# A change to a kernel

A Trainium2 kernel in Tile for eight cores. Each change is traced through the code before it is run; then its result is given, and at the end why.

## The inputs

From the reference program:

~~~python
kernel_name = 'mk_metaformer_d1_conv_nchw384_r4_bbacc4'
~~~

The reference program's inputs, by name, type and shape, before any split over the cores:

~~~text
x: bfloat16 [4, 96, 56, 56]
L0_conv_xl: bfloat16 [1]
L0_conv_qkv_w: bfloat16 [288, 96]
L0_conv_proj_w: bfloat16 [96, 96]
L0_conv_proj_b: bfloat16 [96]
L0_ffn_gate_w: bfloat16 [96, 4]
L0_ffn_gate_b: bfloat16 [4]
L0_ffn_w1: bfloat16 [4, 96, 384]
L0_ffn_b1: bfloat16 [4, 384]
L0_ffn_w2: bfloat16 [4, 384, 96]
L0_ffn_b2: bfloat16 [4, 96]
~~~

## The kernel

This version passes the check below.

~~~python
import numpy as np
import ml_dtypes
import concourse.bass as bass
import concourse.tile as tile
from concourse import mybir
from concourse.libnrt import PhysicalAddress, ArmIdentity
from concourse.replica_groups import get_dma_mask_from_physical
F32 = mybir.dt.float32
BF16 = mybir.dt.bfloat16
ALU = mybir.AluOpType
ACT = mybir.ActivationFunctionType
AX = mybir.AxisListType
C = 96
NT = 14
P = 112
NW = 49
WARM = (6, 3, 14, 0, 10, 8, 0, 3, 3, 2)
def input_shard_spec():
    return {"x": (("core_a", "core_b"), None, "hbm", None)}
def _consts():
    cols = {}
    parts = []
    off = 0
    def add(name, a):
        nonlocal off
        full = np.zeros((128, a.shape[1]), np.float32)
        full[: a.shape[0]] = a
        cols[name] = (off, off + a.shape[1], a.shape[0])
        off += a.shape[1]
        parts.append(full)
    add("c96", 96.0 * np.eye(96) - 1.0)
    add("ident", np.eye(128))
    add("ones", np.ones((128, 1)))
    p = np.arange(P)
    j = (p % 56) // 8
    k = np.arange(27) % 9
    ok = (k[None, :] >= j[:, None]) & (k[None, :] <= j[:, None] + 2)
    add("p7", (j[:, None] == np.arange(7)[None, :]) / 64.0)
    cols["early"] = (0, off, 128)
    hd = np.arange(96) // 12
    add("hm", (hd[:, None] == np.arange(8)[None, :]).astype(np.float32))
    add("dg", (np.arange(52)[:, None] // 4 == np.arange(13)[None, :]).astype(np.float32))
    add("mask", np.tile(np.where(ok, 0.0, -1e30), (1, 14)))
    g = np.zeros((6, 9))
    g[1:6, 1:8] = 1
    add("ing", g.reshape(1, 54))
    return np.concatenate(parts, 1).astype(ml_dtypes.bfloat16), cols
def kernel(tc, ins, outs):
    nc = tc.nc
    out = outs[0]
    arr, cols = _consts()
    NCC = arr.shape[1]
    ctab = nc.inline_tensor(arr, name="consttab")
    x_d = ins["x"][0].rearrange("c h w -> c (h w)")
    by_logical = {ArmIdentity(q, n=128).logical: ArmIdentity(q, n=128).pa for q in range(128)}
    with tc.sbuf_pool(name="sb", bufs=1) as sb, tc.psum_pool(name="ps", bufs=1) as ps, (
        tc.manual_schedule(
            engines={
                mybir.EngineType.PE, mybir.EngineType.Activation, mybir.EngineType.DVE
            }
        )
    ):
        nc.scalar.preload_act_table_set("natural_log_exp_and_others")
        def bank(b, name, shape, dt=F32):
            return ps.tile(shape, dt, name=name, offset=2048 * b)
        wz = sb.tile([128, 512], BF16, name="wz")
        nc.vector.memset(wz[:], 0.0)
        def warm(n, cols=512, b=7):
            w = bank(b, "warm", [128, 512])
            for _ in range(n):
                nc.tensor.matmul(
                    w[:, 0:cols], wz[:, 0:128], wz[:, 0:cols], start=True, stop=True
                )
        warm(7)
        XN = sb.tile([C, 1568], BF16, name="XN")
        cst = sb.tile([128, NCC], BF16, name="cst")
        ne = cols["early"][1]
        nc.sync.dma_start(out=XN[:, 0:784], in_=x_d[:, 0:784])
        nc.scalar.dma_start(out=XN[:, 784:], in_=x_d[:, 784:])
        nc.sync.dma_start(out=cst[:, :ne], in_=ctab[:, 0:ne])
        nc.scalar.dma_start(out=cst[:, ne:], in_=ctab[:, ne:])
        def cc(name, rows=None):
            a, b, r = cols[name]
            return cst[: (rows or r), a:b]
        qkvw = sb.tile([C, 3, C], BF16, name="qkvw")
        qv = ins["L0_conv_qkv_w"].rearrange("(h s d) c -> s h d c", s=3, d=12)
        pw = sb.tile([C, C], BF16, name="pw")
        gwt = sb.tile([C, 4], BF16, name="gwt")
        pbt = sb.tile([C, 1], BF16, name="pbt")
        gbt = sb.tile([128, 4], BF16, name="gbt")
        nc.sync.dma_start(out=gwt[:], in_=ins["L0_ffn_gate_w"][:, :])
        for s in range(3):
            nc.sync.dma_start(out=qkvw[:, s, :], in_=qv[s])
        nc.sync.dma_start(out=pw[:], in_=ins["L0_conv_proj_w"][:, :])
        nc.sync.dma_start(out=pbt[:], in_=ins["L0_conv_proj_b"].rearrange("(c o) -> c o", o=1))
        nc.sync.dma_start(
            out=gbt[:],
            in_=ins["L0_ffn_gate_b"].rearrange("(o e) -> o e", o=1).broadcast_to([128, 4]),
        )
        W1 = sb.tile([C + 1, 4, 384], BF16, name="W1")
        nc.sync.dma_start(out=W1[0:C], in_=ins["L0_ffn_w1"].rearrange("e d h -> d e h"))
        nc.sync.dma_start(
            out=W1[C : C + 1], in_=ins["L0_ffn_b1"].rearrange("(o e) h -> o e h", o=1)
        )
        W2 = sb.tile([128, 4, 3, C], BF16, name="W2")
        for e in range(4):
            nc.sync.dma_start(
                out=W2[:, e], in_=ins["L0_ffn_w2"][e].rearrange("(k p) d -> p k d", p=128)
            )
        B2 = sb.tile([52, C], BF16, name="B2")
        nc.sync.dma_start(
            out=B2[:], in_=ins["L0_ffn_b2"][:, :].unsqueeze(0).broadcast_to([13, 4, C])
        )
        pid_sp = nc.sync.partition_id()
        pid_dve = nc.vector.partition_id()
        half = pid_dve % 2
        other = (pid_dve + 1) % 2
        def const(name, v):
            t = sb.tile([128, 1], F32, name=name)
            nc.vector.memset(t[:], v)
            return t
        eps1 = const("eps1", 1e-6)
        eps2 = const("eps2", 1e-5)
        sfp = sb.tile([C, 6, 9], BF16, name="sfp")
        nc.vector.memset(sfp[:], 0.0)
        XO = sb.tile([C, 1664], BF16, name="XO")
        AT = sb.tile([54, 1664], BF16, name="AT")
        sq2 = sb.tile([C, 1664], BF16, name="sq2")
        TT = sb.tile([C + 1, 1568], BF16, name="TT")
        for t in (XO, AT, sq2):
            nc.gpsimd.memset(t[:, 1568:], 0.0)
        Sown = sb.tile([C, 7, 2, 7], F32, name="Sown")
        nc.gpsimd.memset(Sown[:], 0.0)
        Srec = sb.tile([C, 7, 2, 7], F32, name="Srec")
        nc.gpsimd.memset(Srec[:, 0:2], 0.0)
        igt = sb.tile([C, 105], BF16, name="igt")
        nc.gpsimd.memset(igt[:, 104:105], 1.0)
        qm = sb.tile([C, 9, 36], BF16, name="qm")
        nc.gpsimd.memset(qm[:], 0.0)
        aT = sb.tile([NW, 8, 6, 9], BF16, name="aT")
        nc.gpsimd.memset(aT[:], 0.0)
        Ad = sb.tile([P, 4 * 225], BF16, name="Ad")
        nc.gpsimd.memset(Ad[:], 0.0)
        nc.gpsimd.tensor_copy(igt[:, 0:96], cc("ident")[:C, :C])
        nc.gpsimd.memset(TT[C : C + 1, :], 1.0)
        Wvm = sb.tile([C, 8, C], BF16, name="Wvm")
        nc.gpsimd.tensor_tensor(
            Wvm[:],
            qkvw[:, 2, :].unsqueeze(1).broadcast_to([C, 8, C]),
            cc("hm").unsqueeze(2).broadcast_to([C, 8, C]),
            ALU.mult,
        )
        def swap(recv, pairs):
            with tc.collective(
                replica_groups=[list(range(8))], shared_outs=[recv], sems=1,
                alternate_barrier_sems=True,
            ) as col:
                (sem,) = col.sems
                for arm in tc.SwitchCoreId([mybir.EngineType.Pool], n=128):
                    rank = arm.logical % 8
                    peer = by_logical[arm.logical - rank + (rank ^ 1)]
                    for to, of in pairs:
                        col.remote_dma(
                            to, of, remote_sem=sem, pid=peer.pnc, routing_id=peer.rid,
                            dma_engine_mask=get_dma_mask_from_physical(
                                arm.pa.phys, peer.phys
                            ),
                        )
                    n = bin(get_dma_mask_from_physical(peer.phys, arm.pa.phys)).count("1")
                    col.wait_inc(sem, n * len(pairs), acquire=[recv])
        GR = ((0, 448), (448, 896), (896, 1344), (1344, 1568))
        offs = (half * 1120, half * 224 + 448, other * 672 + 224, other * 1344)
        for (a, b), off in zip(GR, offs):
            nc.vector.tensor_copy(XO[:, a:b], XN[:, bass.ds(off, b - a)])
        xcs = sb.tile([P, NT, 97], BF16, name="xcs")
        rs = sb.tile([P, NT], F32, name="rs")
        lnv = sb.tile([P, NT], F32, name="lnv")
        prs = sb.tile([P, NT, 7], BF16, name="prs")
        pss = bank(5, "pss", [P, NT])
        psf = bank(6, "psf", [C, 28])
        def tiles(q):
            return range(4 * q, min(4 * q + 4, NT))
        def ssum(q, sq):
            for t, i in enumerate(tiles(q)):
                nc.tensor.matmul(
                    pss[:, i : i + 1], sq[:, t * P : (t + 1) * P], cc("ones")[:C, :],
                    start=True, stop=True,
                )
        sqs = []
        for q, (a, b) in enumerate(GR):
            n = (b - a) // P
            pxc = bank(q % 3, "pxc", [C, 512])[:, 0 : b - a]
            pxt = bank(3 + q % 2, "pxt", [P, 512])[:, 0 : 96 * n].rearrange(
                "p (t c) -> p t c", c=96
            )
            nc.tensor.matmul(pxc, cc("c96", C), XO[:, a:b], start=True, stop=True)
            for t, i in enumerate(tiles(q)):
                nc.tensor.matmul(
                    pxt[:, t, :], XO[:, i * P : (i + 1) * P], cc("c96", C),
                    start=True, stop=True,
                )
            sq = sb.tile([C, 448], BF16, name="sq", tag="sq", bufs=4)
            nc.scalar.activation(sq[:, : b - a], pxc, ACT.Square, scale=1.0 / 96.0)
            nc.vector.tensor_scalar(
                xcs[:, 4 * q : 4 * q + n, 0:96], pxt, 1.0 / 96.0, None, ALU.mult
            )
            if q:
                ssum(q - 1, sqs[-1])
            sqs.append(sq)
        pgc = bank(1, "pgc", [C, 4])
        nc.tensor.matmul(pgc[:], cc("c96", C), gwt[:], start=True, stop=True)
        psw = bank(2, "psw", [C, 2, C])
        for s in range(2):
            nc.tensor.matmul(
                psw[:, s, :], qkvw[:, s, :], cc("ident")[:C, :C], start=True, stop=True
            )
        ssum(3, sqs[3])
        nc.scalar.activation(lnv[:], pss[:], ACT.Ln, bias=eps1[:P], scale=1.0 / 96.0)
        nc.scalar.activation(rs[:], lnv[:], ACT.Exp, scale=-0.5)
        nc.scalar.activation(xcs[:, :, 96:97], lnv[:].unsqueeze(2), ACT.Exp, scale=0.5)
        nc.scalar.copy(igt[:, 96:100], pgc[:])
        wT = sb.tile([C, 2, C], BF16, name="wT")
        nc.scalar.copy(wT[:], psw[:])
        warm(WARM[0], 256)
        nc.vector.tensor_tensor(
            prs[:],
            cc("p7", P).unsqueeze(1).broadcast_to([P, NT, 7]),
            rs[:].unsqueeze(2).broadcast_to([P, NT, 7]),
            ALU.mult,
        )
        for q in (3, 2, 1, 0):
            for i in tiles(q):
                nc.tensor.matmul(
                    psf[:, 7 * q : 7 * q + 7], xcs[:, i, 0:96], prs[:, i, :],
                    start=(i == 12), stop=True, skip_group_check=True,
                )
        sfs = sb.tile([C, 2, 7], F32, name="sfs")
        sfr = sb.tile([C, 2, 7], F32, name="sfr")
        nc.vector.tensor_copy(sfs[:], psf[:, 14:28].rearrange("c (a b) -> c a b", b=7))
        swap(sfr[:], [(sfr[:], sfs[:])])
        nc.vector.tensor_copy(
            sfp[:, 1:4, 1:8], psf[:, 0:21].rearrange("c (a b) -> c a b", b=7)
        )
        nc.vector.tensor_tensor(igt[:, 100:104], pgc[:], igt[:, 96:100], ALU.subtract)
        rss = sb.tile([P, NT], F32, name="rss")
        nc.vector.tensor_scalar(rss[:], rs[:], float(C) ** -0.5, None, ALU.mult)
        WV = sb.tile([C, 8, 105], BF16, name="WV")
        warm(WARM[1], 256)
        NE = 105
        psp = bank(0, "psp", [C, NE])
        nc.tensor.matmul(psp[:], pw[:], igt[:], start=True, stop=True)
        psb = bank(1, "psb", [1, NE])
        nc.tensor.matmul(psb[:], pbt[:], igt[:], start=True, stop=True)
        pT = sb.tile([C, NE], BF16, name="pT")
        nc.scalar.copy(pT[:], psp[:])
        pbe = sb.tile([1, NE], BF16, name="pbe")
        nc.scalar.copy(pbe[:], psb[:])
        nc.vector.tensor_tensor(sfp[:, 4, 1:8], sfs[:, 1, :], sfr[:, 1, :], ALU.add)
        nc.vector.tensor_copy(sfp[:, 5, 1:8], sfr[:, 0, :])
        warm(WARM[9], 256)
        E = sb.tile([P, NT, 27], F32, name="E")
        sm = sb.tile([P, NT], F32, name="sm")
        rsum = sb.tile([P, NT], F32, name="rsum")
        Ars = sb.tile([P, NT, 27], BF16, name="Ars")
        w = sb.tile([P, NT], F32, name="w")
        mx = sb.tile([P, NT], F32, name="mx")
        HG = ((0, 7), (7, 14))
        pls = []
        for g, (t0, t1) in enumerate(HG):
            n = t1 - t0
            pl = bank(3 + g, "pl", [P, 512])[:, 0 : 27 * n]
            nc.tensor.matmul(
                pl, cc("ident")[:P, :P], cc("mask", P)[:, 0 : 27 * n],
                start=True, stop=True, skip_group_check=True,
            )
            pl3 = pl.rearrange("p (t k) -> p t k", k=27)
            for i in range(t0, t1):
                q = i // 4
                nc.tensor.matmul(
                    pl3[:, i - t0, :],
                    XO[:, i * P : (i + 1) * P],
                    sfp[:, q : q + 3, :].rearrange("c a b -> c (a b)"),
                    start=False, stop=True, skip_group_check=True,
                )
            pls.append(pl3)
        pwvs = []
        for g in range(2):
            pwv = bank((2, 0)[g], "pwv", [C, 4, NE])
            for h in range(4):
                nc.tensor.matmul(
                    pwv[:, h, :], Wvm[:, 4 * g + h, :], pT[:], start=True, stop=True
                )
            pwvs.append(pwv)
        warm(WARM[2], 256)
        d = sb.tile([P, NT, 27], F32, name="d")
        def b27(a):
            return a.unsqueeze(2).broadcast_to([P, 7, 27])
        for g, (t0, t1) in enumerate(HG):
            gs = slice(t0, t1)
            nc.vector.tensor_reduce(mx[:, gs], pls[g], AX.X, ALU.max)
            nc.vector.tensor_tensor(d[:, gs, :], pls[g], b27(mx[:, gs]), ALU.subtract)
            nc.vector.tensor_tensor(d[:, gs, :], d[:, gs, :], b27(rss[:, gs]), ALU.mult)
            nc.scalar.activation(E[:, gs, :], d[:, gs, :], ACT.Exp)
        g0, g1 = (slice(a, b) for a, b in HG)
        nc.vector.tensor_reduce(sm[:, g0], E[:, g0, :], AX.X, ALU.add)
        nc.vector.reciprocal(rsum[:, g0], sm[:, g0])
        nc.vector.tensor_reduce(sm[:, g1], E[:, g1, :], AX.X, ALU.add)
        nc.vector.tensor_tensor(w[:, g0], rsum[:, g0], rs[:, g0], ALU.mult)
        nc.vector.reciprocal(rsum[:, g1], sm[:, g1])
        nc.vector.tensor_tensor(Ars[:, g0, :], E[:, g0, :], b27(w[:, g0]), ALU.mult)
        nc.vector.tensor_tensor(w[:, g1], rsum[:, g1], rs[:, g1], ALU.mult)
        nc.vector.tensor_tensor(Ars[:, g1, :], E[:, g1, :], b27(w[:, g1]), ALU.mult)
        pSA = bank(5, "pSA", [C, 2, 64])
        for g, (t0, t1) in enumerate(HG):
            for v in range(2):
                for i in range(t0, t1):
                    q = i // 4
                    lhs = xcs[:, i, 0:96] if v == 0 else xcs[:, i, 96:97].broadcast_to([P, C])
                    nc.tensor.matmul(
                        pSA[:, v, 9 * q : 9 * q + 27], lhs, Ars[:, i, :],
                        start=(i == 0 and v == 0), stop=True, skip_group_check=True,
                    )
        for g in range(2):
            nc.scalar.copy(WV[:, 4 * g : 4 * g + 4, :], pwvs[g][:])
        band = Ad[:].rearrange("p (q y) -> p q y", y=225)[:, :, 0:216].rearrange(
            "p q (t k) -> p q t k", k=54
        )[:, :, :, 0:27]
        nc.vector.tensor_tensor(
            band[:, 0:3],
            E[:, 0:12, :].rearrange("p (q t) k -> p q t k", t=4),
            rsum[:, 0:12].rearrange("p (q t) -> p q t", t=4)
            .unsqueeze(3).broadcast_to([P, 3, 4, 27]),
            ALU.mult,
        )
        nc.vector.tensor_tensor(
            band[:, 3, 0:2],
            E[:, 12:14, :],
            rsum[:, 12:14].unsqueeze(2).broadcast_to([P, 2, 27]),
            ALU.mult,
        )
        inner = (
            pSA[:, :, 0:54].rearrange("c v (a b) -> c a v b", b=9)[:, 1:6, :, 1:8]
        )
        Ssend = sb.tile([C, 5, 2, 7], F32, name="Ssend")
        nc.vector.tensor_copy(Ssend[:, ::-1], inner)
        swap(Srec[:, 2:7], [(Srec[:, 2:7], Ssend[:])])
        nc.scalar.copy(Sown[:, 0:5, 0, :], inner[:, :, 0, :])
        nc.scalar.activation(Sown[:, 0:5, 1, :], inner[:, :, 1, :], ACT.Copy, bias=1e-12)
        B2blk = sb.tile([52, 13, C], BF16, name="B2blk")
        nc.gpsimd.tensor_tensor(
            B2blk[:],
            B2[:].unsqueeze(1).broadcast_to([52, 13, C]),
            cc("dg").unsqueeze(2).broadcast_to([52, 13, C]),
            ALU.mult,
        )
        for g in range(2):
            ptr = bank((6, 0)[g], "ptr", [54, 784], BF16)
            for t in range(7):
                i = 7 * g + t
                nc.tensor.transpose(
                    ptr[:, t * P : t * P + P], Ad[:, 54 * i : 54 * i + 54], cc("ident")[:P, :P]
                )
            if g == 0:
                nc.scalar.copy(AT[:, 0:784], ptr[:])
            else:
                nc.vector.tensor_copy(AT[:, 784:1568], ptr[:])
        warm(WARM[4], 256)
        St = sb.tile([C, 7, 2, 7], F32, name="St")
        nc.vector.tensor_tensor(St[:], Sown[:], Srec[:], ALU.add)
        ra = sb.tile([C, 7, 7], F32, name="ra")
        nc.vector.reciprocal(ra[:], St[:, :, 1, :])
        sft = sb.tile([C, 7, 7], BF16, name="sft")
        nc.vector.tensor_tensor(sft[:], St[:, :, 0, :], ra[:], ALU.mult)
        sfl = sft[:].rearrange("c a b -> c (a b)")
        pq = bank(1, "pq", [C, 35])
        pk = bank(2, "pk", [C, NW])
        nc.tensor.matmul(pq[:], wT[:, 0, :], sfl[:, 0:35], start=True, stop=True)
        nc.tensor.matmul(pk[:], wT[:, 1, :], sfl, start=True, stop=True)
        nc.vector.scalar_tensor_tensor(
            qm[:, 0:8, 0:35],
            pq[:].unsqueeze(1).broadcast_to([C, 8, 35]),
            12.0 ** -0.5,
            cc("hm").unsqueeze(2).broadcast_to([C, 8, 35]),
            ALU.mult, ALU.mult,
        )
        kb = sb.tile([C, NW], BF16, name="kb")
        nc.scalar.copy(kb[:], pk[:])
        VP8 = sb.tile([NW, 8, NE], BF16, name="VP8")
        for g in range(2):
            pvp = bank((3, 4)[g], "pvp", [NW, 4, NE])
            nc.tensor.matmul(
                pvp[:].rearrange("n h o -> n (h o)"), sfl,
                WV[:, 4 * g : 4 * g + 4, :].rearrange("c h o -> c (h o)"),
                start=True, stop=True,
            )
            nc.scalar.copy(VP8[:, 4 * g : 4 * g + 4, :], pvp[:])
        G = 108
        plg = bank(5, "plg", [G, 3, NW])
        for i in range(3):
            nc.tensor.matmul(
                plg[:, i, :], qm[:, 3 * i : 3 * i + 3, :].rearrange("c a b -> c (a b)"), kb[:],
                start=True, stop=True,
            )
        NTK = 13
        LCH = ((0, 512), (512, 1024), (1024, 1536), (1536, 1568))
        CH = ((0, 512), (512, 1024), (1024, 1344), (1344, 1568))
        TL = [(128 * t, 128) for t in range(10)] + [(1280, 64), (1344, 128), (1472, 96)]
        CT = ((0, 4), (4, 8), (8, 11), (11, 13))
        L = [bank((1, 2, 0)[k], f"L{k}", [C, 512]) for k in range(3)]
        sx = bank(6, "sx", [128, 512])
        pg = sx[:, 0:104].rearrange("p (t g) -> p t g", g=8)
        pxd = sx[:C, 128:160]
        pxs = [L[0][:], L[1][:], L[2][:], pxd]
        for k in range(3):
            a, b = LCH[k]
            nc.tensor.matmul(pxs[k], cc("c96", C), XO[:, a:b], start=True, stop=False)
        for t, (a, n) in enumerate(TL):
            nc.tensor.matmul(
                pg[:, t, :], XO[:, a : a + 128], igt[:, 96:104],
                start=(t == 0), stop=True, skip_group_check=True,
            )
        nc.tensor.matmul(
            pxd, cc("c96", C), XO[:, 1536:1568], start=False, stop=True, skip_group_check=True
        )
        warm(WARM[5], 256)
        amx = sb.tile([G, 3], F32, name="amx")
        nc.vector.tensor_reduce(amx[:], plg[:], AX.X, ALU.max, negate=True)
        ae = sb.tile([G, 3, NW], F32, name="ae")
        asm = sb.tile([G, 3], F32, name="asm")
        for i in range(3):
            nc.scalar.activation(
                ae[:, i, :], plg[:, i, :], ACT.Exp, bias=amx[:, i : i + 1],
                accum_out=asm[:, i : i + 1],
            )
        nc.vector.reciprocal(asm[:], asm[:])
        at = sb.tile([G, 3, NW], BF16, name="at")
        nc.vector.tensor_tensor(
            at[:], ae[:], asm[:].unsqueeze(2).broadcast_to([G, 3, NW]), ALU.mult
        )
        patA = bank(3, "patA", [NW, 2, G], BF16)
        patB = bank(4, "patB", [NW, G], BF16)
        for i in range(2):
            nc.tensor.transpose(patA[:, i, :], at[:, i, :], cc("ident")[:G, :G])
        nc.tensor.transpose(patB[:], at[:, 2, :], cc("ident")[:G, :G])
        def heads(a, n):
            return a.rearrange("n (h m) -> n h m", m=36)[:, 0:n, 0:35].rearrange(
                "n h (a b) -> n h a b", b=7
            )
        nc.vector.tensor_copy(
            aT[:, 0:6, 1:6, 1:8], heads(patA[:].rearrange("n g m -> n (g m)"), 6)
        )
        nc.scalar.copy(aT[:, 6:8, 1:6, 1:8], heads(patB[:], 2))
        ppo = bank(5, "ppo", [54, NE])
        nc.tensor.matmul(ppo[:], cc("ing"), pbe[:], start=True, stop=False)
        warm(WARM[6], 256)
        for h in (6, 7, 0, 1, 2, 3, 4, 5):
            nc.tensor.matmul(
                ppo[:], aT[:, h].rearrange("n a b -> n (a b)"), VP8[:, h, :],
                start=False, stop=(h == 5),
            )
        warm(WARM[7], 256)
        poc = sb.tile([54, C], BF16, name="poc")
        nc.vector.tensor_scalar(
            poc[:], ppo[:, 0:96], 96.0, ppo[:, 104:105], ALU.mult, ALU.subtract
        )
        po = sb.tile([54, NE], BF16, name="po")
        nc.scalar.copy(po[:], ppo[:])
        for k in (1, 0, 2):
            a, b = LCH[k]
            nc.tensor.matmul(pxs[k], poc[:], AT[:, a:b], start=False, stop=True)
        nc.tensor.matmul(
            pxd, poc[:], AT[:, 1536:1568], start=False, stop=True, skip_group_check=True
        )
        for t, (a, n) in enumerate(TL):
            nc.tensor.matmul(
                pg[:, t, :], AT[:, a : a + 128], po[:, 96:104],
                start=False, stop=True, skip_group_check=True,
            )
        x2c = sb.tile([C, 1568], BF16, name="x2c")
        def center(k):
            a, b = LCH[k]
            nc.vector.tensor_scalar(x2c[:, a:b], pxs[k], 1.0 / 96.0, None, ALU.mult)
        for k in (0, 2, 3):
            a, b = LCH[k]
            nc.scalar.activation(sq2[:, a:b], pxs[k], ACT.Square, scale=1.0 / 96.0)
        center(1)
        nc.vector.tensor_tensor(sq2[:, 512:1024], x2c[:, 512:1024], x2c[:, 512:1024], ALU.mult)
        center(0)
        center(3)
        px5 = bank(5, "px5", [128, 512])
        warm(6, 256)
        pss2 = px5[:, 0:NTK]
        for t in (0, 1, 2, 3, 4, 5, 6, 7, 8, 9, 10, 11, 12):
            a = TL[t][0]
            nc.tensor.matmul(
                pss2[:, t : t + 1], sq2[:, a : a + 128], cc("ones")[:C, :],
                start=True, stop=True,
            )
        ln2 = sb.tile([128, NTK], F32, name="ln2")
        nc.scalar.activation(ln2[:], pss2, ACT.Ln, bias=eps2[:], scale=1.0 / 96.0)
        rsb = sb.tile([128, NTK], BF16, name="rsb")
        nc.scalar.activation(rsb[:], ln2[:], ACT.Exp, scale=-0.5)
        rsn = sb.tile([128, NTK], F32, name="rsn")
        nc.scalar.activation(rsn[:], ln2[:], ACT.Exp, scale=-0.5)
        prb = [bank((3, 4, 7)[k], f"prb{k}", [C, 512]) for k in range(3)]
        prb.append(px5[:C, 64:96])
        warm(WARM[8], 256)
        for t, (a, n) in enumerate(TL):
            for k, (la, lb) in enumerate(LCH):
                lo, hi = max(a, la), min(a + n, lb)
                if lo < hi:
                    nc.tensor.matmul(
                        prb[k][:, lo - la : hi - la],
                        rsb[:, t : t + 1].broadcast_to([128, C]),
                        cc("ident")[:, lo - a : hi - a], start=True, stop=True,
                    )
        def t4(name):
            return sb.tile([128, NTK, 4], F32, name=name)
        def b14(a):
            return a.unsqueeze(2).broadcast_to([128, NTK, 4])
        def norm(k):
            a, b = LCH[k]
            nc.vector.tensor_tensor(TT[0:C, a:b], prb[k][:, : b - a], x2c[:, a:b], ALU.mult)
        g0 = t4("g0")
        nc.vector.tensor_copy(g0[:], pg[:, :, 0:4])
        center(2)
        g1 = t4("g1")
        nc.vector.tensor_tensor(g1[:], pg[:, :, 4:8], g0[:], ALU.add)
        nc.vector.scalar_tensor_tensor(
            g1[:], g1[:], 1.0 / 96.0, b14(rsn[:]), ALU.mult, ALU.mult
        )
        nc.vector.tensor_tensor(
            g1[:], g1[:], gbt[:].unsqueeze(1).broadcast_to([128, NTK, 4]), ALU.add
        )
        gm = sb.tile([128, NTK], F32, name="gm")
        nc.vector.tensor_reduce(gm[:], g1[:], AX.X, ALU.max)
        nc.vector.tensor_tensor(g1[:], g1[:], b14(gm[:]), ALU.subtract)
        norm(0)
        ge = t4("ge")
        nc.scalar.activation(ge[:], g1[:], ACT.Exp)
        M = t4("M")
        MT = sb.tile([52, 128], BF16, name="MT")
        g2 = t4("g2")
        nc.vector.tensor_scalar(g2[:], g1[:], 0.0, -1e30, ALU.is_ge, ALU.mult)
        nc.vector.tensor_tensor(g2[:], g2[:], g1[:], ALU.add)
        norm(1)
        nc.vector.tensor_reduce(gm[:], g2[:], AX.X, ALU.max)
        nc.vector.tensor_tensor(g2[:], g1[:], b14(gm[:]), ALU.is_ge)
        gz = sb.tile([128, NTK], F32, name="gz")
        nc.vector.tensor_reduce(gz[:], ge[:], AX.X, ALU.add)
        nc.vector.tensor_tensor(g2[:], g2[:], ge[:], ALU.mult)
        gs2 = sb.tile([128, NTK], F32, name="gs2")
        nc.vector.tensor_reduce(gs2[:], g2[:], AX.X, ALU.add)
        norm(3)
        nc.vector.scalar_tensor_tensor(gs2[:], gz[:], 1e-9, gs2[:], ALU.mult, ALU.add)
        nc.vector.reciprocal(gs2[:], gs2[:])
        nc.vector.tensor_tensor(M[:], g2[:], b14(gs2[:]), ALU.mult)
        norm(2)
        Mb = sb.tile([128, NTK, 4], BF16, name="Mb")
        nc.vector.tensor_copy(Mb[:], M[:])
        warm(0, 256)
        land = sb.tile([C, 8, 1344], BF16, name="land")
        land3 = sb.tile([C, 4, 2, 224], BF16, name="land3")
        osb = sb.tile([C, 1568], BF16, name="osb")
        small = [0]
        def sbank(name, shape, dt=F32):
            small[0] ^= 1
            return bank(6 + small[0], name, shape, dt)
        def gate_bias():
            pmt = sbank("pmt", [52, 128], BF16)
            nc.tensor.transpose(pmt[:], Mb[:].rearrange("p t e -> p (t e)"), cc("ident"))
            nc.vector.tensor_copy(MT[:], pmt[:])
        acc = {}
        def first_half(i, k, e):
            a, b = CH[k]
            n = b - a
            big = bank(3 * (i % 2), "big", [128, 3, 512])
            for j in range(3):
                nc.tensor.matmul(
                    big[:, j, 0:n], W1[:, e, j * 128 : (j + 1) * 128], TT[:, a:b],
                    start=True, stop=True,
                )
            h = sb.tile([128, 3, 512], BF16, name="h", tag="h", bufs=3)
            nc.scalar.activation(h[:, :, 0:n], big[:, :, 0:n], ACT.Gelu)
            return h
        def second_half(k, e, h):
            if e == 0:
                acc[k] = (
                    sb.tile([128, 4, C], F32, name="acc", tag="acc", bufs=2),
                    sb.tile([128, 4, C], BF16, name="accb", tag="accb", bufs=2),
                )
            ac, acb = acc[k]
            py = sbank("py", [128, 4, C])
            t0, t1 = CT[k]
            for t in range(t0, t1):
                a, m = TL[t]
                c0 = a - CH[k][0]
                for j in range(3):
                    nc.tensor.matmul(
                        py[:m, t - t0, :], h[:, j, c0 : c0 + m], W2[:, e, j, :],
                        start=(j == 0), stop=(j == 2),
                    )
            for t in range(t0, t1):
                m = TL[t][1]
                u = t - t0
                gcol = M[:m, t, e : e + 1]
                if e == 0:
                    nc.vector.tensor_scalar(ac[:m, u, :], py[:m, u, :], gcol, None, ALU.mult)
                else:
                    dst = acb if e == 3 else ac
                    nc.vector.scalar_tensor_tensor(
                        dst[:m, u, :], py[:m, u, :], gcol, ac[:m, u, :], ALU.mult, ALU.add
                    )
        def finish(k):
            a, b = CH[k]
            acb = acc[k][1]
            pf = sbank("pf", [C, 512])
            t0, t1 = CT[k]
            nc.tensor.matmul(
                pf[:, : b - a], po[:, 0:96], AT[:, a:b], start=True, stop=True,
                skip_group_check=True,
            )
            for t in range(t0, t1):
                m = TL[t][1]
                c0 = TL[t][0] - a
                nc.tensor.matmul(
                    pf[:, c0 : c0 + m], B2blk[:, t, :], MT[:, :m],
                    start=False, stop=True, skip_group_check=True,
                )
            for t in range(t0, t1):
                m = TL[t][1]
                c0 = TL[t][0] - a
                nc.tensor.matmul(
                    pf[:, c0 : c0 + m], acb[:m, t - t0, :], cc("ident")[:m, :m],
                    start=False, stop=True, skip_group_check=True,
                )
            nc.vector.tensor_tensor(osb[:, a:b], pf[:, : b - a], XO[:, a:b], ALU.add)
        steps = [(k, e) for k in range(4) for e in range(4)]
        hs = {}
        for i, (k, e) in enumerate(steps):
            hs[i] = first_half(i, k, e)
            if i >= 1:
                second_half(*steps[i - 1], hs[i - 1])
            if i == 2:
                gate_bias()
            if i >= 2 and steps[i - 2][1] == 3:
                finish(steps[i - 2][0])
        second_half(*steps[-1], hs[15])
        finish(3)
        with tc.collective(
            replica_groups=[list(range(8))], shared_outs=[land[:], land3[:]], sems=4
        ) as col:
            sems = col.sems
            for arm in tc.SwitchCoreId([mybir.EngineType.Pool], n=128):
                rank = arm.logical % 8
                base = arm.logical - rank
                dst = by_logical[base]
                if rank == 0:
                    col.wait_entry_barrier(synchronizes=[land[:], land3[:]])
                for g, (a, b) in enumerate(GR):
                    to = land[:, rank, a:b] if g < 3 else land3[:, rank // 2, rank % 2, :]
                    if rank == 0:
                        nc.gpsimd.tensor_copy(to, osb[:, a:b])
                        tot = sum(
                            bin(get_dma_mask_from_physical(
                                by_logical[base + q].phys, dst.phys)).count("1")
                            for q in range(1, 8)
                        )
                        col.wait_inc(
                            sems[g], tot, acquire=[land[:, :, a:b] if g < 3 else land3[:]]
                        )
                    else:
                        mask = get_dma_mask_from_physical(arm.pa.phys, dst.phys)
                        col.remote_dma(
                            to, osb[:, a:b],
                            remote_sem=sems[g], pid=dst.pnc, routing_id=dst.rid,
                            dma_engine_mask=mask,
                        )
            o = out.rearrange("i c h w -> c i (h w)")
            lv = land[:].rearrange("c (i h) t -> c i h t", h=2)
            for g, (a, b) in enumerate(GR[:3]):
                for hh in range(2):
                    d = a if hh == 0 else 3136 - b
                    nc.sync.dma_start(
                        out=o[:, :, d : d + b - a], in_=lv[:, :, hh, a:b], cond=(pid_sp == 0)
                    )
            nc.sync.dma_start(
                out=o[:, :, 1344:1792], in_=land3[:].rearrange("c i h t -> c i (h t)"),
                cond=(pid_sp == 0),
            )
~~~

## The check

Each version is built for the chip and then run in the instruction-level simulator with its race detector on. The run must end, and the outputs must be finite and agree with the reference within bounds. A version can fail by a data race, a semaphore race, a deadlock, NaN or inf, wrong values, a read of memory that it has not written, or a refusal by the build. The simulator fills memory that was never written with NaN and refuses most reads of bytes that still belong to an earlier tile. Tile gives a tile its slot at its first write; tiles of one tag take their slots in the order in which the code first writes them, while other ready work may be reordered; a deadlock over slots is found when the kernel is built.

## Change 1, to the kernel above

~~~diff
--- before.py
+++ after.py
@@ -14,7 +14,7 @@
 NT = 14
 P = 112
 NW = 49
-WARM = (6, 3, 14, 0, 10, 8, 0, 3, 3, 2)
+WARM = (5, 3, 12, 0, 5, 6, 0, 2, 3, 2)
 def input_shard_spec():
     return {"x": (("core_a", "core_b"), None, "hbm", None)}
 def _consts():
@@ -107,9 +107,10 @@
             nc.sync.dma_start(
                 out=W2[:, e], in_=ins["L0_ffn_w2"][e].rearrange("(k p) d -> p k d", p=128)
             )
-        B2 = sb.tile([52, C], BF16, name="B2")
+        B2 = sb.tile([65, C], BF16, name="B2")
+        nc.gpsimd.memset(B2[32:65, :], 0.0)
         nc.sync.dma_start(
-            out=B2[:], in_=ins["L0_ffn_b2"][:, :].unsqueeze(0).broadcast_to([13, 4, C])
+            out=B2[:52], in_=ins["L0_ffn_b2"][:, :].unsqueeze(0).broadcast_to([13, 4, C])
         )
         pid_sp = nc.sync.partition_id()
         pid_dve = nc.vector.partition_id()
@@ -124,11 +125,13 @@
         sfp = sb.tile([C, 6, 9], BF16, name="sfp")
         nc.vector.memset(sfp[:], 0.0)
         XO = sb.tile([C, 1664], BF16, name="XO")
-        AT = sb.tile([54, 1664], BF16, name="AT")
+        AT = sb.tile([65, 1664], BF16, name="AT")
         sq2 = sb.tile([C, 1664], BF16, name="sq2")
         TT = sb.tile([C + 1, 1568], BF16, name="TT")
-        for t in (XO, AT, sq2):
+        for t in (XO, sq2):
             nc.gpsimd.memset(t[:, 1568:], 0.0)
+        xcs = sb.tile([P, NT, 128], BF16, name="xcs")
+        sq1 = sb.tile([C, 1600], BF16, name="sq1")
         Sown = sb.tile([C, 7, 2, 7], F32, name="Sown")
         nc.gpsimd.memset(Sown[:], 0.0)
         Srec = sb.tile([C, 7, 2, 7], F32, name="Srec")
@@ -141,6 +144,15 @@
         nc.gpsimd.memset(aT[:], 0.0)
         Ad = sb.tile([P, 4 * 225], BF16, name="Ad")
         nc.gpsimd.memset(Ad[:], 0.0)
+        po = sb.tile([65, 105], BF16, name="po")
+        poc = sb.tile([65, C], BF16, name="poc")
+        MT = sb.tile([65, 128], BF16, name="MT")
+        for t in (po, poc, MT):
+            nc.gpsimd.memset(t[32:65, :], 0.0)
+        nc.gpsimd.memset(AT[:, 1568:], 0.0)
+        nc.gpsimd.memset(AT[32:65, 0:1568], 0.0)
+        nc.gpsimd.memset(xcs[:, :, 97:128], 0.0)
+        nc.gpsimd.memset(sq1[:, 1568:], 0.0)
         nc.gpsimd.tensor_copy(igt[:, 0:96], cc("ident")[:C, :C])
         nc.gpsimd.memset(TT[C : C + 1, :], 1.0)
         Wvm = sb.tile([C, 8, C], BF16, name="Wvm")
@@ -172,41 +184,38 @@
         offs = (half * 1120, half * 224 + 448, other * 672 + 224, other * 1344)
         for (a, b), off in zip(GR, offs):
             nc.vector.tensor_copy(XO[:, a:b], XN[:, bass.ds(off, b - a)])
-        xcs = sb.tile([P, NT, 97], BF16, name="xcs")
         rs = sb.tile([P, NT], F32, name="rs")
         lnv = sb.tile([P, NT], F32, name="lnv")
         prs = sb.tile([P, NT, 7], BF16, name="prs")
-        pss = bank(5, "pss", [P, NT])
-        psf = bank(6, "psf", [C, 28])
+        pss = bank(5, "pss", [128, NT])
+        psf = bank(6, "psf", [128, 28])
         def tiles(q):
             return range(4 * q, min(4 * q + 4, NT))
-        def ssum(q, sq):
-            for t, i in enumerate(tiles(q)):
-                nc.tensor.matmul(
-                    pss[:, i : i + 1], sq[:, t * P : (t + 1) * P], cc("ones")[:C, :],
+        def ssum(q):
+            for i in tiles(q):
+                nc.tensor.matmul(
+                    pss[:, i : i + 1], sq1[:, i * P : i * P + 128], cc("ones")[:C, :],
                     start=True, stop=True,
                 )
-        sqs = []
         for q, (a, b) in enumerate(GR):
             n = (b - a) // P
             pxc = bank(q % 3, "pxc", [C, 512])[:, 0 : b - a]
-            pxt = bank(3 + q % 2, "pxt", [P, 512])[:, 0 : 96 * n].rearrange(
+            pxt = bank(3 + q % 2, "pxt", [128, 512])[:, 0 : 96 * n].rearrange(
                 "p (t c) -> p t c", c=96
             )
             nc.tensor.matmul(pxc, cc("c96", C), XO[:, a:b], start=True, stop=True)
             for t, i in enumerate(tiles(q)):
                 nc.tensor.matmul(
-                    pxt[:, t, :], XO[:, i * P : (i + 1) * P], cc("c96", C),
+                    pxt[:, t, :], XO[:, i * P : i * P + 128], cc("c96", C),
                     start=True, stop=True,
                 )
-            sq = sb.tile([C, 448], BF16, name="sq", tag="sq", bufs=4)
-            nc.scalar.activation(sq[:, : b - a], pxc, ACT.Square, scale=1.0 / 96.0)
+            nc.scalar.activation(sq1[:, a:b], pxc, ACT.Square, scale=1.0 / 96.0)
             nc.vector.tensor_scalar(
-                xcs[:, 4 * q : 4 * q + n, 0:96], pxt, 1.0 / 96.0, None, ALU.mult
-            )
-            if q:
-                ssum(q - 1, sqs[-1])
-            sqs.append(sq)
+                xcs[:, 4 * q : 4 * q + n, 0:96], pxt[:P], 1.0 / 96.0, None, ALU.mult
+            )
+            if q > 1:
+                ssum(q - 2)
+        ssum(2)
         pgc = bank(1, "pgc", [C, 4])
         nc.tensor.matmul(pgc[:], cc("c96", C), gwt[:], start=True, stop=True)
         psw = bank(2, "psw", [C, 2, C])
@@ -214,8 +223,8 @@
             nc.tensor.matmul(
                 psw[:, s, :], qkvw[:, s, :], cc("ident")[:C, :C], start=True, stop=True
             )
-        ssum(3, sqs[3])
-        nc.scalar.activation(lnv[:], pss[:], ACT.Ln, bias=eps1[:P], scale=1.0 / 96.0)
+        ssum(3)
+        nc.scalar.activation(lnv[:], pss[:P], ACT.Ln, bias=eps1[:P], scale=1.0 / 96.0)
         nc.scalar.activation(rs[:], lnv[:], ACT.Exp, scale=-0.5)
         nc.scalar.activation(xcs[:, :, 96:97], lnv[:].unsqueeze(2), ACT.Exp, scale=0.5)
         nc.scalar.copy(igt[:, 96:100], pgc[:])
@@ -231,15 +240,15 @@
         for q in (3, 2, 1, 0):
             for i in tiles(q):
                 nc.tensor.matmul(
-                    psf[:, 7 * q : 7 * q + 7], xcs[:, i, 0:96], prs[:, i, :],
+                    psf[:, 7 * q : 7 * q + 7], xcs[:, i, :], prs[:, i, :],
                     start=(i == 12), stop=True, skip_group_check=True,
                 )
         sfs = sb.tile([C, 2, 7], F32, name="sfs")
         sfr = sb.tile([C, 2, 7], F32, name="sfr")
-        nc.vector.tensor_copy(sfs[:], psf[:, 14:28].rearrange("c (a b) -> c a b", b=7))
+        nc.vector.tensor_copy(sfs[:], psf[:C, 14:28].rearrange("c (a b) -> c a b", b=7))
         swap(sfr[:], [(sfr[:], sfs[:])])
         nc.vector.tensor_copy(
-            sfp[:, 1:4, 1:8], psf[:, 0:21].rearrange("c (a b) -> c a b", b=7)
+            sfp[:, 1:4, 1:8], psf[:C, 0:21].rearrange("c (a b) -> c a b", b=7)
         )
         nc.vector.tensor_tensor(igt[:, 100:104], pgc[:], igt[:, 96:100], ALU.subtract)
         rss = sb.tile([P, NT], F32, name="rss")
@@ -268,9 +277,9 @@
         pls = []
         for g, (t0, t1) in enumerate(HG):
             n = t1 - t0
-            pl = bank(3 + g, "pl", [P, 512])[:, 0 : 27 * n]
-            nc.tensor.matmul(
-                pl, cc("ident")[:P, :P], cc("mask", P)[:, 0 : 27 * n],
+            pl = bank(3 + g, "pl", [128, 512])[:, 0 : 27 * n]
+            nc.tensor.matmul(
+                pl, cc("ident")[:P, :], cc("mask", P)[:, 0 : 27 * n],
                 start=True, stop=True, skip_group_check=True,
             )
             pl3 = pl.rearrange("p (t k) -> p t k", k=27)
@@ -278,11 +287,11 @@
                 q = i // 4
                 nc.tensor.matmul(
                     pl3[:, i - t0, :],
-                    XO[:, i * P : (i + 1) * P],
+                    XO[:, i * P : i * P + 128],
                     sfp[:, q : q + 3, :].rearrange("c a b -> c (a b)"),
                     start=False, stop=True, skip_group_check=True,
                 )
-            pls.append(pl3)
+            pls.append(pl3[:P])
         pwvs = []
         for g in range(2):
             pwv = bank((2, 0)[g], "pwv", [C, 4, NE])
@@ -295,13 +304,14 @@
         d = sb.tile([P, NT, 27], F32, name="d")
         def b27(a):
             return a.unsqueeze(2).broadcast_to([P, 7, 27])
-        for g, (t0, t1) in enumerate(HG):
-            gs = slice(t0, t1)
-            nc.vector.tensor_reduce(mx[:, gs], pls[g], AX.X, ALU.max)
-            nc.vector.tensor_tensor(d[:, gs, :], pls[g], b27(mx[:, gs]), ALU.subtract)
+        g0, g1 = (slice(a, b) for a, b in HG)
+        for gs, pl3 in zip((g0, g1), pls):
+            nc.vector.tensor_reduce(mx[:, gs], pl3, AX.X, ALU.max)
+        for gs, pl3 in zip((g0, g1), pls):
+            nc.vector.tensor_tensor(d[:, gs, :], pl3, b27(mx[:, gs]), ALU.subtract)
+        for gs in (g0, g1):
             nc.vector.tensor_tensor(d[:, gs, :], d[:, gs, :], b27(rss[:, gs]), ALU.mult)
             nc.scalar.activation(E[:, gs, :], d[:, gs, :], ACT.Exp)
-        g0, g1 = (slice(a, b) for a, b in HG)
         nc.vector.tensor_reduce(sm[:, g0], E[:, g0, :], AX.X, ALU.add)
         nc.vector.reciprocal(rsum[:, g0], sm[:, g0])
         nc.vector.tensor_reduce(sm[:, g1], E[:, g1, :], AX.X, ALU.add)
@@ -310,12 +320,12 @@
         nc.vector.tensor_tensor(Ars[:, g0, :], E[:, g0, :], b27(w[:, g0]), ALU.mult)
         nc.vector.tensor_tensor(w[:, g1], rsum[:, g1], rs[:, g1], ALU.mult)
         nc.vector.tensor_tensor(Ars[:, g1, :], E[:, g1, :], b27(w[:, g1]), ALU.mult)
-        pSA = bank(5, "pSA", [C, 2, 64])
+        pSA = bank(5, "pSA", [128, 2, 64])
         for g, (t0, t1) in enumerate(HG):
             for v in range(2):
                 for i in range(t0, t1):
                     q = i // 4
-                    lhs = xcs[:, i, 0:96] if v == 0 else xcs[:, i, 96:97].broadcast_to([P, C])
+                    lhs = xcs[:, i, :] if v == 0 else xcs[:, i, 96:97].broadcast_to([P, 128])
                     nc.tensor.matmul(
                         pSA[:, v, 9 * q : 9 * q + 27], lhs, Ars[:, i, :],
                         start=(i == 0 and v == 0), stop=True, skip_group_check=True,
@@ -339,18 +349,18 @@
             ALU.mult,
         )
         inner = (
-            pSA[:, :, 0:54].rearrange("c v (a b) -> c a v b", b=9)[:, 1:6, :, 1:8]
+            pSA[:C, :, 0:54].rearrange("c v (a b) -> c a v b", b=9)[:, 1:6, :, 1:8]
         )
         Ssend = sb.tile([C, 5, 2, 7], F32, name="Ssend")
         nc.vector.tensor_copy(Ssend[:, ::-1], inner)
         swap(Srec[:, 2:7], [(Srec[:, 2:7], Ssend[:])])
         nc.scalar.copy(Sown[:, 0:5, 0, :], inner[:, :, 0, :])
         nc.scalar.activation(Sown[:, 0:5, 1, :], inner[:, :, 1, :], ACT.Copy, bias=1e-12)
-        B2blk = sb.tile([52, 13, C], BF16, name="B2blk")
+        B2blk = sb.tile([65, 13, C], BF16, name="B2blk")
         nc.gpsimd.tensor_tensor(
             B2blk[:],
-            B2[:].unsqueeze(1).broadcast_to([52, 13, C]),
-            cc("dg").unsqueeze(2).broadcast_to([52, 13, C]),
+            B2[:].unsqueeze(1).broadcast_to([65, 13, C]),
+            cc("dg", 65).unsqueeze(2).broadcast_to([65, 13, C]),
             ALU.mult,
         )
         for g in range(2):
@@ -360,10 +370,7 @@
                 nc.tensor.transpose(
                     ptr[:, t * P : t * P + P], Ad[:, 54 * i : 54 * i + 54], cc("ident")[:P, :P]
                 )
-            if g == 0:
-                nc.scalar.copy(AT[:, 0:784], ptr[:])
-            else:
-                nc.vector.tensor_copy(AT[:, 784:1568], ptr[:])
+            nc.scalar.copy(AT[:54, 784 * g : 784 * g + 784], ptr[:])
         warm(WARM[4], 256)
         St = sb.tile([C, 7, 2, 7], F32, name="St")
         nc.vector.tensor_tensor(St[:], Sown[:], Srec[:], ALU.add)
@@ -459,12 +466,10 @@
                 start=False, stop=(h == 5),
             )
         warm(WARM[7], 256)
-        poc = sb.tile([54, C], BF16, name="poc")
         nc.vector.tensor_scalar(
-            poc[:], ppo[:, 0:96], 96.0, ppo[:, 104:105], ALU.mult, ALU.subtract
-        )
-        po = sb.tile([54, NE], BF16, name="po")
-        nc.scalar.copy(po[:], ppo[:])
+            poc[:54], ppo[:, 0:96], 96.0, ppo[:, 104:105], ALU.mult, ALU.subtract
+        )
+        nc.scalar.copy(po[:54], ppo[:])
         for k in (1, 0, 2):
             a, b = LCH[k]
             nc.tensor.matmul(pxs[k], poc[:], AT[:, a:b], start=False, stop=True)
@@ -488,7 +493,7 @@
         center(0)
         center(3)
         px5 = bank(5, "px5", [128, 512])
-        warm(6, 256)
+        warm(5, 256)
         pss2 = px5[:, 0:NTK]
         for t in (0, 1, 2, 3, 4, 5, 6, 7, 8, 9, 10, 11, 12):
             a = TL[t][0]
@@ -536,10 +541,10 @@
         nc.vector.tensor_reduce(gm[:], g1[:], AX.X, ALU.max)
         nc.vector.tensor_tensor(g1[:], g1[:], b14(gm[:]), ALU.subtract)
         norm(0)
+        norm(3)
         ge = t4("ge")
         nc.scalar.activation(ge[:], g1[:], ACT.Exp)
         M = t4("M")
-        MT = sb.tile([52, 128], BF16, name="MT")
         g2 = t4("g2")
         nc.vector.tensor_scalar(g2[:], g1[:], 0.0, -1e30, ALU.is_ge, ALU.mult)
         nc.vector.tensor_tensor(g2[:], g2[:], g1[:], ALU.add)
@@ -551,7 +556,6 @@
         nc.vector.tensor_tensor(g2[:], g2[:], ge[:], ALU.mult)
         gs2 = sb.tile([128, NTK], F32, name="gs2")
         nc.vector.tensor_reduce(gs2[:], g2[:], AX.X, ALU.add)
-        norm(3)
         nc.vector.scalar_tensor_tensor(gs2[:], gz[:], 1e-9, gs2[:], ALU.mult, ALU.add)
         nc.vector.reciprocal(gs2[:], gs2[:])
         nc.vector.tensor_tensor(M[:], g2[:], b14(gs2[:]), ALU.mult)
@@ -567,9 +571,9 @@
             small[0] ^= 1
             return bank(6 + small[0], name, shape, dt)
         def gate_bias():
-            pmt = sbank("pmt", [52, 128], BF16)
+            pmt = bank(7, "pmt", [52, 128], BF16)
             nc.tensor.transpose(pmt[:], Mb[:].rearrange("p t e -> p (t e)"), cc("ident"))
-            nc.vector.tensor_copy(MT[:], pmt[:])
+            nc.vector.tensor_copy(MT[:52], pmt[:])
         acc = {}
         def first_half(i, k, e):
             a, b = CH[k]
@@ -597,7 +601,7 @@
                 c0 = a - CH[k][0]
                 for j in range(3):
                     nc.tensor.matmul(
-                        py[:m, t - t0, :], h[:, j, c0 : c0 + m], W2[:, e, j, :],
+                        py[:, t - t0, :], h[:, j, c0 : c0 + 128], W2[:, e, j, :],
                         start=(j == 0), stop=(j == 2),
                     )
             for t in range(t0, t1):
@@ -639,12 +643,12 @@
         hs = {}
         for i, (k, e) in enumerate(steps):
             hs[i] = first_half(i, k, e)
+            if i >= 2 and steps[i - 2][1] == 3:
+                finish(steps[i - 2][0])
             if i >= 1:
                 second_half(*steps[i - 1], hs[i - 1])
-            if i == 2:
+            if i == 1:
                 gate_bias()
-            if i >= 2 and steps[i - 2][1] == 3:
-                finish(steps[i - 2][0])
         second_half(*steps[-1], hs[15])
         finish(3)
         with tc.collective(
~~~

### Trace

1. The diff in order.
   - `WARM` counts shrink (dummy matmuls into bank 7).
   - `B2` grows to [65, 96], with a gpsimd memset of rows 32:65 and the DMA narrowed to `[:52]`.
   - `AT` grows to 65 rows. `xcs` becomes [112, 14, 128] and moves up. `sq1` [96, 1600] replaces the tag `sq`.
   - `po`, `poc` and `MT` move up with 65 rows, and rows 32:65 are memset. `AT`, `xcs[:, :, 97:128]` and `sq1[:, 1568:]` get memsets.
   - `pss`, `psf`, `pxt`, `pl` and `pSA` get 128 rows, and lhs slices become 128 wide. `ssum` lags by two groups.
   - The softmax order changes, and `B2blk` gets 65 rows. Both `AT` copies go to ScalarE, and the second `warm(6)` becomes 5.
   - `norm(3)` moves earlier. `pmt` goes to fixed bank 7.
   - `second_half` reads `h[:, j, c0 : c0 + 128]` into `py[:, t - t0, :]`.
   - `finish` and `gate_bias` move within the step loop.

2. `WARM`: each `warm` matmul reads `wz`, which is memset over all of [128, 512], and nothing reads the result. Fewer of them remove no data.

3. Wide slices of `XO`: does `XO[:, i * P : i * P + 128]` reach unwritten columns? For i=0 it covers 0:128; for i=3, 336:464, where 448:464 comes from group 1. For i=13 it covers 1456:1584, where 1568:1584 comes from the memset of `t[:, 1568:]`. All four `XO` copies are issued before the loop, so a recorded writer exists for each. Covered.

4. `sq1`: `ssum(q)` reads 16 columns of the following tile. At q=2, `ssum(0)` reads up to i=3, 336:464; group 1 squares were written at q=1. At q=3, `ssum(1)` reaches i=7, 784:912, where 896:912 is from q=2. After the loop `ssum(2)` reaches i=11, 1232:1360, where 1344:1360 is from group 3. `ssum(3)` ends at 1584, inside the memset range 1568:1600. The two-group lag is what makes this work.

5. `xcs`: DVE writes 0:96, `xcs[:, :, 96:97]` comes from the Exp activation, and gpsimd zeroes 97:128. The `psf` matmuls and the `v == 0` matmuls of `pSA` read all 128 columns after those lines. Output rows 96:128 are finite and unread, since readers use `psf[:C]` and `pSA[:C]`. `start=(i == 12)` and `start=(i == 0 and v == 0)` now cover all four quadrants, matching every later write in the group.

6. `pl`: the mask matmul has lhsT `cc("ident")[:P, :]`, [112, 128], giving 128 rows × 189 columns, 756 bytes in one bank. Rows 112:128 receive zeros with `start=True`, then the wide `XO` product. The softmax loops use `pl3`, which is already `[:P]`; the reorder keeps max, subtract, multiply, Exp per half. Sound.

7. The 65-row operands: is every row written? `po`, `poc`, `MT` and `B2` have rows 32:65 zeroed and rows 0:54 or 0:52 overwritten later, so 0:32 comes from the later write. `AT` has `AT[:, 1568:]` and `AT[32:65, 0:1568]` zeroed, then `AT[:54, ...]` copied in two halves of 784. `pg` reads `AT[:, 1472:1600]`, all covered. `B2blk` multiplies `B2` rows 0:65 by `cc("dg", 65)`; `full = np.zeros((128, ...))` pads that column block, so rows 52:65 are zero. Overlapping writes follow program order through Tile's tracking.

8. Could the memsets on partitions 32:65 be refused? They start on a quadrant boundary and span 33 partitions. The Trainium skill does not say whether a length limit attaches to a start at 32, so some risk of a build refusal remains, with no printed line to prove it.

9. `gate_bias` at i=1: `Mb` is complete before the loop. `py` of step 0 uses `small` 1, bank 7; `pmt` then takes bank 7, so it waits for DVE to read that `py`. Those DVE ops precede the `MT` copy in program order, and the next `py` goes to bank 6. No cycle. `finish(0)` runs at i=5, after `second_half` for step 3 at i=4 wrote `acb`, and before step 4's `py`. `acc` has two buffers, enough for k and k+1. The order holds.

10. `second_half`: does `h[:, j, c0 : c0 + 128]` stay inside what the Gelu wrote? `first_half` writes `h[:, :, 0:n]` with n = b − a.
    - k=0 and k=1: n=512, c0 = 0, 128, 256, 384, last read 384:512. Written.
    - k=2: n=320. Tiles 8, 9, 10 start at 1024, 1152, 1280, so c0 = 0, 128, 256. The third read is 256:384, and columns 320:384 are not written by this tile.
    - k=3: n=224. Tiles at 1344 and 1472 give c0 = 0, 128; the second read is 128:256, and columns 224:256 are unwritten.

11. Who wrote columns 320:384 at k=2, e=0? That is step i=8, tag `h`, `bufs=3`, so its slot is 8 % 3 = 2, last held by step 5 (k=1, e=1), which filled 512 columns. No memset or other line writes them under the new tile. So the matmul lhsT names bytes still belonging to the tile of step 5. The values are finite and would land only in `py` rows 64:128 of the third group, and `gcol` readers use `py[:m, ...]` with m=64, so the answer would not be spoiled. The check nevertheless refuses most reads of bytes that belong to an earlier tile, and this read is by the PE itself, as the lhsT of a matmul. The old `c0 : c0 + m` stopped at exactly 256 + 64 = 320.

12. Weighing: steps 2 to 7 and 9 close on explicit writers. Step 11 does not depend on the schedule: every core reaches i=9, where `second_half(2, 0)` reads columns 320:384 of an `h` tile that never wrote them. The build risk of step 8 would come first, but no printed rule supports it. The forecast is a refused read of another tile's leftover data.

Verdict before the run: it reads memory that it has not written, or goes out of bounds (chance of passing: 13 in 100).

### Result

The version was refused by the build.

~~~text
AssertionError: Memset output 0 (B2_139) accesses 33 partitions starting at partition 32; an SBUF/PSUM operand of a non-DMA instruction must start at partition 0 (up to 128 partitions), 64 (up to 64) or 32 or 96 (up to 32)
~~~

## Trying a fix

The message names the added memset of `B2[32:65, :]`: 33 partitions from partition 32, where a non-DMA operand may span at most 32. Step 8 saw this risk and set it aside. `t[32:65, :]` for `po`, `poc` and `MT`, and `AT[32:65, 0:1568]`, make the same slip. Each repair has to zero the rows above the data from a legal start. Starting at 0 allows all 65 rows, and the later writes replace the lower ones. It also gives the `B2` memset the same Q7 core split as the Pool product `B2blk`, which a split at 32 and 64 would not. Step 11's fault lies behind the message: `h` needs columns 320:384 for k=2 and 224:256 for k=3. Zeroing them keeps the 128-column operand.

~~~diff
--- before.py
+++ after.py
@@ -109,5 +109,5 @@
             )
         B2 = sb.tile([65, C], BF16, name="B2")
-        nc.gpsimd.memset(B2[32:65, :], 0.0)
+        nc.gpsimd.memset(B2[:], 0.0)
         nc.sync.dma_start(
             out=B2[:52], in_=ins["L0_ffn_b2"][:, :].unsqueeze(0).broadcast_to([13, 4, C])
@@ -149,7 +149,7 @@
         MT = sb.tile([65, 128], BF16, name="MT")
         for t in (po, poc, MT):
-            nc.gpsimd.memset(t[32:65, :], 0.0)
+            nc.gpsimd.memset(t[:], 0.0)
         nc.gpsimd.memset(AT[:, 1568:], 0.0)
-        nc.gpsimd.memset(AT[32:65, 0:1568], 0.0)
+        nc.gpsimd.memset(AT[:, 0:1568], 0.0)
         nc.gpsimd.memset(xcs[:, :, 97:128], 0.0)
         nc.gpsimd.memset(sq1[:, 1568:], 0.0)
@@ -586,4 +586,6 @@
                 )
             h = sb.tile([128, 3, 512], BF16, name="h", tag="h", bufs=3)
+            if n % 128:
+                nc.gpsimd.memset(h[:, :, n : n + 128 - n % 128], 0.0)
             nc.scalar.activation(h[:, :, 0:n], big[:, :, 0:n], ACT.Gelu)
             return h
~~~

All five zeroed tiles now start at partition 0 with 65 rows, inside the limit of 128, and the data writes follow in program order. The tails of `h` end at 384 and 256, exactly where the widest reads end. The new risk is that a Pool memset becomes the first write of eight `h` tiles; it waits only for matmuls three steps back, so no cycle shows. Another fault hidden by the early build refusal remains possible. Chance of passing: 82 in 100.

The patched version passed the check.

The pass confirms that the five changed memsets satisfy the build and that the patched program meets the check, though the patched version was not run on a chip. It does not show that the `h` hunk was needed, since no run tested it alone. The patch cures the refusal and keeps the padding. Its cost is extra Pool work: it zeroes lower rows that are overwritten later, and eight `h` tails. Going back to `c0 : c0 + m` would have been another way to keep the read inside written columns.

## Why change 1 failed

A start at a quadrant boundary is not enough: the length limit depends on which partition the operand starts at. The rule comes from the build's message.

Before the change these lines could not meet it. `B2`, `poc`, `po` and `MT` had no padding rows, and the DMA, the copies and the `poc` arithmetic filled them whole; the `AT` memset cleared only a column tail and started at partition 0.

The trace in hindsight. Step 8 stopped short. It counted "33 partitions" from partition 32 correctly and named the risk, but left it open "with no printed line to prove it"; step 12 then ranked it below step 11. The printed slice `[32:65]` gave both numbers; the limit for a start at 32 comes from the message.

Step 11's read of `h` columns 320:384 follows from the code, but no run shows its refusal: the build stopped earlier, and the patched version zeroes those columns in the same patch. The wide read `c0 : c0 + 128` stays.

Step 12 rightly names i=9 for `second_half(2, 0)`. Its forecast, a refused read of leftover data, is not the refusal that came.

Step 4 reached the right result, but its last sentence is false. The `ssum` call stands after the Square activation of the same pass, so with a lag of one group `ssum(0)` at q=1 would also find columns 448:464 written. The lag of two is not what makes the wide read sound.

To carry over. When a change pads tiles to more rows and clears only the tail, check the start and length of each slice given to a compute instruction: from partition 0 at most 128 partitions, from 64 at most 64, from 32 or 96 at most 32, so `32:65` is one too many.
